# Filler matmuls on the tensor engine through the start-up phase of the two-layer graph kernel

A Trainium2 kernel in raw Bass, reviewed for correctness before it was run.

## The reference

~~~python
import numpy as np
import jax
import jax.numpy as jnp
def _softmax(x, axis=-1):
    return jax.nn.softmax(x, axis=axis)
def _gelu(x):
    return jax.nn.gelu(x, approximate=True)
def _silu(x):
    return jax.nn.silu(x)
def _sigmoid(x):
    return jax.nn.sigmoid(x)
def _layernorm(x, axis=-1, eps=1e-5):
    m = jnp.mean(x, axis=axis, keepdims=True)
    v = jnp.var(x, axis=axis, keepdims=True)
    return (x - m) / jnp.sqrt(v + eps)
def _scatter_add(tgt, idx, src, axis=0):
    return tgt.at[idx].add(src)
def _segment_sum(src, seg, n):
    return jax.ops.segment_sum(src, seg, n)
kernel_name = 'mk_adj_preln_d2_adj_512_219ef6'
def setup_inputs(seed: int = 0):
    np.random.seed(seed)
    _w = jnp.asarray
    def _rec_inputs():
        import jax
        import jax.numpy as jnp
        _gk = jax.random.key(seed)
        x = 7.22e-05 + 1 * jax.random.normal(jax.random.fold_in(_gk, 1), (128, 128, 512), jnp.float32)
        _w = (1.0 + jnp.arange(128, dtype=jnp.float32)) ** -0.5
        _w = _w / _w.mean()
        _pij = jnp.clip(0.0625 * _w[:, None] * _w[None, :], 0.0, 1.0)
        _a = jax.random.uniform(jax.random.fold_in(_gk, 2), (128, 128, 128)) < _pij
        _a = jnp.logical_or(_a, jnp.swapaxes(_a, -1, -2))
        _a = jnp.logical_or(_a, jnp.eye(128, dtype=bool))
        _af = _a.astype(jnp.float32)
        _af = _af * jax.random.uniform(jax.random.fold_in(_gk, 3), (128, 128, 128), jnp.float32, 0.05, 1)
        adj = _af
        return x, adj
    x, adj = _rec_inputs()
    def _L0_gnn_setup():
        import jax, jax.numpy as jnp
        import numpy as np
        B, N, F_IN, F_OUT = (8, 2048, 512, 512)
        key = jax.random.key(seed)
        k1, k2, k3, k4 = jax.random.split(key, 4)
        X = jax.random.normal(k1, (B, N, F_IN), dtype=jnp.float32)
        A = jax.random.uniform(k2, (B, N, N), dtype=jnp.float32)
        bound = 1.0 / np.sqrt(F_IN)
        W = jax.random.uniform(k3, (F_IN, F_OUT), dtype=jnp.float32, minval=-bound, maxval=bound)
        b = jax.random.uniform(k4, (F_OUT,), dtype=jnp.float32, minval=-bound, maxval=bound)
        return {'X': X, 'A': A, 'W': W, 'b': b}
    _L0_gnn_all = _L0_gnn_setup()
    _L0_gnn_in = {k: v for k, v in _L0_gnn_all.items() if k in ('W', 'b', )}
    del _L0_gnn_all
    def _L1_gnn_setup():
        import jax, jax.numpy as jnp
        import numpy as np
        EPS_LN = 1e-05
        def hypergraph_conv(x, adj, W, b):
            N, C, _ = adj.shape
            H = (adj != 0).astype(x.dtype)
            w = adj.reshape(N, -1)[:, :C]
            xw = jnp.einsum('ncd,hd->nch', x, W)
            Dn = jnp.einsum('nce,ne->nc', H, w)
            Dn = jnp.where(Dn > 0, 1.0 / Dn, 0.0)
            Be = H.sum(axis=1)
            Be = jnp.where(Be > 0, 1.0 / Be, 0.0)
            m = Be[:, :, None] * jnp.einsum('nce,nch->neh', H, xw)
            out = Dn[:, :, None] * jnp.einsum('nce,neh->nch', H, m)
            return out + b
        def layer_norm(x, g, b):
            mu = jnp.mean(x, axis=-1, keepdims=True)
            var = jnp.var(x, axis=-1, keepdims=True)
            return (x - mu) * jax.lax.rsqrt(var + EPS_LN) * g + b
        key = jax.random.key(seed)
        ks = jax.random.split(key, 4)
        N, C, Din, Dh, Dout = (16, 1024, 512, 1024, 512)
        x = jax.random.normal(ks[0], (N, C, Din), dtype=jnp.float32)
        adj = jax.random.uniform(ks[1], (N, C, C), dtype=jnp.float32, minval=0.1, maxval=1.0)
        W1 = jax.random.normal(ks[2], (Dh, Din), dtype=jnp.float32) * (1.0 / np.sqrt(Din))
        b1 = jnp.zeros((Dh,), dtype=jnp.float32)
        gamma = jnp.ones((Dh,), dtype=jnp.float32)
        beta = jnp.zeros((Dh,), dtype=jnp.float32)
        W2 = jax.random.normal(ks[3], (Dout, Dh), dtype=jnp.float32) * (1.0 / np.sqrt(Dh))
        b2 = jnp.zeros((Dout,), dtype=jnp.float32)
        return {'x': x, 'adj': adj, 'W1': W1, 'b1': b1, 'gamma': gamma, 'beta': beta, 'W2': W2, 'b2': b2}
    _L1_gnn_all = _L1_gnn_setup()
    _L1_gnn_in = {k: v for k, v in _L1_gnn_all.items() if k in ('W1', 'b1', 'gamma', 'beta', 'W2', 'b2', )}
    del _L1_gnn_all
    return {
        "x": x,
        "adj": adj,
        "L0_gnn_W": _L0_gnn_in["W"],
        "L0_gnn_b": _L0_gnn_in["b"],
        "L1_gnn_W1": _L1_gnn_in["W1"],
        "L1_gnn_b1": _L1_gnn_in["b1"],
        "L1_gnn_gamma": _L1_gnn_in["gamma"],
        "L1_gnn_beta": _L1_gnn_in["beta"],
        "L1_gnn_W2": _L1_gnn_in["W2"],
        "L1_gnn_b2": _L1_gnn_in["b2"],
    }
def reference(x, adj, L0_gnn_W, L0_gnn_b, L1_gnn_W1, L1_gnn_b1, L1_gnn_gamma, L1_gnn_beta, L1_gnn_W2, L1_gnn_b2):
    import jax
    import jax.numpy as jnp
    def _L0_gnn_ref(X, A, W, b):
        import jax, jax.numpy as jnp
        import numpy as np
        B, N, F_IN, F_OUT = (8, 2048, 512, 512)
        A_hat = A + jnp.eye(A.shape[-1], dtype=A.dtype)
        d_inv_sqrt = A_hat.sum(axis=-1) ** (-0.5)
        L = A_hat * d_inv_sqrt[:, :, None] * d_inv_sqrt[:, None, :]
        x = X @ W + b
        return jnp.einsum('bij,bjf->bif', L, x)
    def _L1_gnn_ref(x, adj, W1, b1, gamma, beta, W2, b2):
        import jax, jax.numpy as jnp
        import numpy as np
        EPS_LN = 1e-05
        def hypergraph_conv(x, adj, W, b):
            N, C, _ = adj.shape
            H = (adj != 0).astype(x.dtype)
            w = adj.reshape(N, -1)[:, :C]
            xw = jnp.einsum('ncd,hd->nch', x, W)
            Dn = jnp.einsum('nce,ne->nc', H, w)
            Dn = jnp.where(Dn > 0, 1.0 / Dn, 0.0)
            Be = H.sum(axis=1)
            Be = jnp.where(Be > 0, 1.0 / Be, 0.0)
            m = Be[:, :, None] * jnp.einsum('nce,nch->neh', H, xw)
            out = Dn[:, :, None] * jnp.einsum('nce,neh->nch', H, m)
            return out + b
        def layer_norm(x, g, b):
            mu = jnp.mean(x, axis=-1, keepdims=True)
            var = jnp.var(x, axis=-1, keepdims=True)
            return (x - mu) * jax.lax.rsqrt(var + EPS_LN) * g + b
        h = jax.nn.relu(hypergraph_conv(x, adj, W1, b1))
        h = layer_norm(h, gamma, beta)
        y = hypergraph_conv(h, adj, W2, b2)
        return y + x
    h = jnp.maximum(_layernorm(x, axis=-1), 0.0)
    x = x + _L0_gnn_ref(h, adj, L0_gnn_W, L0_gnn_b)
    h = jnp.maximum(_layernorm(x, axis=-1), 0.0)
    x = x + _L1_gnn_ref(h, adj, L1_gnn_W1, L1_gnn_b1, L1_gnn_gamma, L1_gnn_beta, L1_gnn_W2, L1_gnn_b2)
    return x
_drawn_inputs = setup_inputs
def setup_inputs(seed=0):
    import zlib
    import numpy as np
    out = dict(_drawn_inputs(seed))
    spreads = {'L1_gnn_b1': (0.0, 0.1),
     'L1_gnn_gamma': (1.0, 0.2),
     'L1_gnn_beta': (0.0, 0.1),
     'L1_gnn_b2': (0.0, 0.322)}
    factors = {}
    for name, (base, spread) in spreads.items():
        noise = np.random.default_rng([zlib.crc32(name.encode()), seed]).standard_normal(out[name].shape)
        drawn = base * np.exp(spread * noise) if base else spread * noise
        out[name] = jnp.asarray(drawn.astype(out[name].dtype))
    for name, factor in factors.items():
        out[name] = (out[name] * factor).astype(out[name].dtype)
    return out
~~~

## The kernel before

This version passed the check below.

Parts that the change does not touch are left out, as marked.

~~~python
import concourse.bass as bass
from concourse import mybir
from contextlib import ExitStack
def kernel_body(
    nc: bass.Bass,
    x: bass.AP,
    adj: bass.AP,
    W: bass.AP,
    b: bass.AP,
    W1T: bass.AP,
    b1: bass.AP,
    gamma: bass.AP,
    beta: bass.AP,
    W2T: bass.AP,
    b2: bass.AP,
    out: bass.AP,
):
    F32, F16, BF16, I32 = mybir.dt.float32, mybir.dt.float16, mybir.dt.bfloat16, mybir.dt.int32
    ALU = mybir.AluOpType
    ACT = mybir.ActivationFunctionType
    AX = mybir.AxisListType
    NG, N, DIN = x.shape
    DH = W1T.shape[1]
    CH = 512
    KI, KH = DIN // 128, DH // 128
    NP = NG // 2
    HK = KI // 2
    STEADY_FROM, STEADY_TO = 4, NP - 14
    QW = HK * 128
    EPS = 1e-5
    TINY = 1.1754944e-38
    A_SCALE = 2.0 ** 8
    G_SCALE = 2.0 ** 11
    X_SCALE = 2.0 ** 11
    P_SCALE = 2.0 ** 8
    H_SCALE = 2.0 ** 10
    WR_SCALE = 2.0 ** 11
    T1_SCALE = 2.0 ** 2
    Y_EVAC = 2.0 ** -14
    T1_EVAC = T1_SCALE / (P_SCALE * X_SCALE)
    U_EVAC = 2.0 ** -14
    W_TOP = 2.0 ** 14
    C_UNDO = (1.0 / (A_SCALE * G_SCALE ** 2 * Y_EVAC), WR_SCALE / T1_SCALE, WR_SCALE / (P_SCALE * H_SCALE * U_EVAC))
# ... lines 44 to 46 left out
    with ctx:
        def sb(name, shape, dt=F32):
            return ctx.enter_context(nc.sbuf_tensor(name, shape, dt))
        def sem(name):
            return ctx.enter_context(nc.semaphore(name))
        raw_w0, raw_w1 = sb("raw_w0", [128, KI, DIN]), sb("raw_w1", [128, KI, DH])
        raw_t1, raw_w2 = sb("raw_t1", [128, 4, HK, CH]), sb("raw_w2", [128, KH, DIN])
        w0h, w0l = sb("w0h", [128, KI, DIN], F16), sb("w0l", [128, KI, DIN], F16)
        w1h, w1l = sb("w1h", [128, 7, HK, CH], F16), sb("w1l", [128, 7, HK, CH], F16)
        w2h, w2l = sb("w2h", [128, KH, DIN], F16), sb("w2l", [128, KH, DIN], F16)
        gam, bet = sb("gam", [128, KH]), sb("bet", [128, KH])
        bet_wide = sb("bet_wide", [128, KH, 128])
# ... lines 59 to 65 left out
        ident, ident_a = sb("ident", [128, 128]), sb("ident_a", [128, 128])
        ones_wide = sb("ones_wide", [128, 128])
        neg_half, eps_t = sb("neg_half", [128, 4]), sb("eps_t", [128, 2])
        adj_t = sb("adj_t", [128, 3, 2, N])
        rs, cnt = sb("rs", [128, 2, 2]), sb("cnt", [128, 2, 2])
        ahat = sb("ahat", [128, 2, N])
        A_H = sb("A_H", [128, 2, 2, 3, N], F16)
        A_HT = sb("A_HT", [128, 3, 2, 3, N], F16)
        w_col = sb("w_col", [128, 3, 2])
        cm, inv_t = sb("cm", [128, 2, 2]), sb("inv_t", [128, 2, 2])
        HB_hi, HB_lo = sb("HB_hi", [128, 2, 2, N + 2], F16), sb("HB_lo", [128, 2, 2, N + 2], F16)
        P_hi, P_lo = sb("P_hi", [128, 4, 2, N], F16), sb("P_lo", [128, 4, 2, N], F16)
        q, qdn = sb("q", [128, 2, 2]), sb("qdn", [128, 2, 2])
        dm, ri = sb("dm", [128, 2]), sb("ri", [128, 2])
# ... lines 80 to 84 left out
        h0 = sb("h0", [128, 2, DIN])
        h0_hi, h0_lo = sb("h0_hi", [128, 2, DIN], F16), sb("h0_lo", [128, 2, DIN], F16)
        h0T_hi, h0T_lo = sb("h0T_hi", [128, 2, DIN], F16), sb("h0T_lo", [128, 2, DIN], F16)
        x1 = sb("x1", [128, 4, DIN])
        raw1, st1 = sb("raw1", [128, 2, 6]), sb("st1", [128, 2, 2, 2])
        u1, sc1, nm1 = sb("u1", [128, 2]), sb("sc1", [128, 2, 2]), sb("nm1", [128, 2, 2])
        xh = sb("xh", [128, 2, DIN])
        xh_hi, xh_lo = sb("xh_hi", [128, 2, DIN], F16), sb("xh_lo", [128, 2, DIN], F16)
        tS = sb("tS", [128, 8, QW])
        th, tl = sb("th", [128, 7, QW], F16), sb("tl", [128, 7, QW], F16)
        hsum, nmu, ssq = sb("hsum", [128, 2, 2]), sb("nmu", [128, 2, 2]), sb("ssq", [128, 2, 2])
        u2, sc2, nm2 = sb("u2", [128, 2]), sb("sc2", [128, 2, 2]), sb("nm2", [128, 2, 2])
        base = sb("base", [128, 6, DIN])
        y = raw_w0[:, 0:2, :]
        yh = raw_w0[:, 2, :].bitcast(F16).rearrange("p (g f) -> p g f", g=2)
        yl = raw_w0[:, 3, :].bitcast(F16).rearrange("p (g f) -> p g f", g=2)
        zh = raw_w1
        hnT_hi = raw_t1[:, 0:2, :, :].rearrange("p t k f -> p (t k f)").bitcast(F16).rearrange("p (g f) -> p g f", g=4)
        hnT_lo = raw_t1[:, 2:4, :, :].rearrange("p t k f -> p (t k f)").bitcast(F16).rearrange("p (g f) -> p g f", g=4)
        out_t = raw_w2[:, 0:2, :]
        uh = raw_w2[:, 2, :].bitcast(F16).rearrange("p (g f) -> p g f", g=2)
        ul = raw_w2[:, 3, :].bitcast(F16).rearrange("p (g f) -> p g f", g=2)
        hn_hi = bet_wide[:, 0:4, :].rearrange("p k r -> p (k r)").bitcast(F16)
        hn_lo = bet_wide[:, 4:8, :].rearrange("p k r -> p (k r)").bitcast(F16)
        vq = raw_w2[:, 4:6, :]
        sq_scrap = raw_w2[:, 6:8, :].rearrange("p k f -> p (k f)")
        x1b = b_all
        gram = tS[:, 0:2, 0:N + 1]
        def bank(name):
            return ctx.enter_context(nc.psum_tensor(name, [128, CH], F32))
        ps_e, ps_u, ps_x, ps_y, ps_z = bank("ps_e"), bank("ps_u"), bank("ps_x"), bank("ps_y"), bank("ps_z")
        ps_t, ps_y2, ps_p = bank("ps_t"), bank("ps_y2"), bank("ps_p")
        ps_pp = ps_p[:, :].rearrange("p (g c) -> p g c", g=2)
        GR = (ps_x[:, 0:N], ps_z[:, 0:N])
        SS = (ps_y2[:, 0:N + 1], ps_y2[:, N + 1:2 * N + 1], ps_u[:, 0:KH])
        s_const = sem("consts_built")
        s_bsc = sem("b_scaled")
        s_small, s_b, s_rows = sem("gamma_beta_loaded"), sem("b_loaded"), sem("b1_b2_loaded")
# ... lines 123 to 179 left out
        def u_bank(g):
            return ps_e if g > NG - 4 and (NG - g) % 2 else ps_u
        def done(eng, s, n):
            if n > 0:
# ... lines 184 to 281 left out
            do_ldw(10); do_tr0l(12); do_ldA(12); do_st(2); do_trh(4); do_tr0h(13); do_tr0l(13); do_st(3); do_trA(8)
            do_trl(4); do_trh(5); do_ldX(15); do_trl(5); do_ldw(11)
            for k in range(STEADY_FROM, STEADY_TO):
                do_trh(2 * k - 2); do_trl(2 * k - 2); do_ldA(k+9); do_tr0h(2 * k + 6); do_st(2 * k - 4)
                do_trh(2 * k - 1); do_st(2 * k - 3); do_tr0l(2 * k + 6); do_ldX(2 * k + 8); do_tr0h(2 * k + 7)
                do_trl(2 * k - 1); do_tr0l(2 * k + 7); do_trA(k+5); do_ldX(2 * k + 9); do_ldw(k+8)
            do_trh(NG - 30); do_ldA(NP - 5); do_trl(NG - 30); do_tr0h(NG - 22); do_st(NG - 32); do_trh(NG - 29)
            do_st(NG - 31); do_tr0l(NG - 22); do_ldX(NG - 20); do_tr0h(NG - 21); do_tr0l(NG - 21); do_trl(NG - 29)
            do_trA(NP - 9); do_ldX(NG - 19); do_ldw(NP - 6); do_ldA(NP - 4); do_tr0h(NG - 20); do_tr0l(NG - 20)
            do_st(NG - 30); do_trh(NG - 28); do_st(NG - 29); do_ldX(NG - 18); do_trl(NG - 28); do_trh(NG - 27)
            do_tr0h(NG - 19); do_tr0l(NG - 19); do_trl(NG - 27); do_ldw(NP - 5); do_trA(NP - 8); do_ldX(NG - 17)
            do_ldA(NP - 3); do_trh(NG - 26); do_trl(NG - 26); do_tr0h(NG - 18); do_st(NG - 28); do_trh(NG - 25)
            do_ldX(NG - 16); do_st(NG - 27); do_tr0h(NG - 17); do_tr0l(NG - 18); do_ldw(NP - 4); do_tr0l(NG - 17)
            do_trl(NG - 25); do_trA(NP - 7); do_ldX(NG - 15); do_trh(NG - 24); do_trl(NG - 24); do_ldA(NP - 2)
            do_trh(NG - 23); do_st(NG - 26); do_tr0h(NG - 16); do_trl(NG - 23); do_st(NG - 25); do_ldX(NG - 14)
            do_tr0h(NG - 15); do_tr0l(NG - 16); do_tr0l(NG - 15); do_trA(NP - 6); do_ldX(NG - 13); do_ldw(NP - 3)
            do_ldA(NP - 1); do_tr0h(NG - 14); do_tr0l(NG - 14); do_st(NG - 24); do_trh(NG - 22); do_trl(NG - 22)
            do_st(NG - 23); do_ldX(NG - 12); do_trh(NG - 21); do_trl(NG - 21); do_tr0h(NG - 13); do_tr0l(NG - 13)
            do_ldw(NP - 2); do_trA(NP - 5); do_ldX(NG - 11); do_tr0h(NG - 12); do_tr0l(NG - 12); do_st(NG - 22)
            do_trh(NG - 20); do_st(NG - 21); do_trl(NG - 20); do_trh(NG - 19); do_ldX(NG - 10); do_ldw(NP - 1)
            do_trl(NG - 19); do_tr0h(NG - 11); do_tr0l(NG - 11); do_trA(NP - 4); do_ldX(NG - 9); do_trh(NG - 18)
            do_trl(NG - 18); do_trh(NG - 17); do_tr0h(NG - 10); do_st(NG - 20); do_tr0l(NG - 10); do_st(NG - 19)
            do_ldX(NG - 8); do_tr0h(NG - 9); do_tr0l(NG - 9); do_trl(NG - 17); do_trA(NP - 3); do_ldX(NG - 7)
            do_trh(NG - 16); do_trl(NG - 16); do_tr0h(NG - 8); do_st(NG - 18); do_trh(NG - 15); do_st(NG - 17)
            do_tr0l(NG - 8); do_ldX(NG - 6); do_tr0h(NG - 7); do_trl(NG - 15); do_tr0l(NG - 7); do_trA(NP - 2)
            do_ldX(NG - 5); do_trh(NG - 14); do_trl(NG - 14); do_trh(NG - 13); do_st(NG - 16); do_tr0h(NG - 6)
            do_trl(NG - 13); do_st(NG - 15); do_ldX(NG - 4); do_tr0l(NG - 6); do_tr0h(NG - 5); do_tr0l(NG - 5)
            do_trA(NP - 1); do_ldX(NG - 3); do_tr0h(NG - 4); do_tr0l(NG - 4); do_st(NG - 14); do_trh(NG - 12)
            do_trl(NG - 12); do_st(NG - 13); do_ldX(NG - 2); do_trh(NG - 11); do_trl(NG - 11); do_tr0h(NG - 3)
            do_tr0l(NG - 3); do_ldX(NG - 1); do_tr0h(NG - 2); do_tr0l(NG - 2); do_trh(NG - 10); do_trl(NG - 10)
            do_st(NG - 12); do_trh(NG - 9); do_trl(NG - 9); do_st(NG - 11); do_tr0h(NG - 1); do_tr0l(NG - 1)
            do_trh(NG - 8); do_trl(NG - 8); do_st(NG - 10); do_trh(NG - 7); do_trl(NG - 7); do_st(NG - 9)
            do_trh(NG - 6); do_trl(NG - 6); do_st(NG - 8); do_trh(NG - 5); do_st(NG - 7); do_trl(NG - 5)
            do_trh(NG - 4); do_trl(NG - 4); do_trh(NG - 3); do_st(NG - 6); do_trl(NG - 3); do_st(NG - 5)
            do_trh(NG - 2); do_trl(NG - 2); do_st(NG - 4); do_trh(NG - 1); do_trl(NG - 1); do_st(NG - 3)
            do_st(NG - 2); do_st(NG - 1)
            for g in (NG - 2, NG - 1):
                landed(sp, s_st, g)
        @block.tensor
        def _(pe):
            def aggregate(ps, lhs_hi, lhs_lo, rhs_hi, rhs_lo):
                for j in range(KI):
                    f = slice(j * 128, (j + 1) * 128)
                    pe.matmul(ps[:, f], lhs_hi[:, f], rhs_hi, start=True, stop=False)
                    pe.matmul(ps[:, f], lhs_hi[:, f], rhs_lo, start=False, stop=False)
                    mm = pe.matmul(ps[:, f], lhs_lo[:, f], rhs_hi, start=False, stop=True)
                return mm
            def with_weights(ps, t_hi, t_lo, w_hi_, w_lo_, blocks, first=None, low=None):
                for n, (t, w) in enumerate(((t_hi, w_hi_), (t_hi, w_lo_), (t_lo, w_hi_))):
                    if low is not None and n == 2:
                        landed(pe, *low)
                    for j in range(blocks):
                        if first is not None and n < 2:
                            pe.wait_ge(first[n], j + 1)
                        mm = pe.matmul(ps, t[:, j * 128:(j + 1) * 128], w[:, j, :],
                                       start=(n == 0 and j == 0), stop=(n == 2 and j == blocks - 1))
                return mm
            def quarter(ps, p, t_at, w_at, begins):
                if p == 0:
                    pe.wait_ge(s_wh[1], w_at + 1)
                    pe.wait_ge(s_wl[1], w_at + 1)
                for n, (t, w) in enumerate(((th, w1h), (th, w1l), (tl, w1h))):
                    for j in range(HK):
                        mm = pe.matmul(ps[:, :], t[:, t_at - 1, j * 128:(j + 1) * 128], w[:, w_at, j, :],
                                       start=(begins and n == 0 and j == 0), stop=(n == 2 and j == HK - 1),
                                       skip_group_check=True)
                return mm
            def gram_of_weight(n, raw, blocks):
                for j in blocks:
                    block_landed(pe, n, j)
                    upper = raw[:, j, :].bitcast(BF16).rearrange("p (c two) -> p c two", two=2)[:, :, 1]
                    last = raw.shape[2] // 128 - 1
                    for c in range(last + 1):
                        cols = slice(c * 128, (c + 1) * 128)
                        mm = pe.matmul(GR[n], upper[:, cols], upper[:, cols], start=(j == 0 and c == 0),
                                       stop=(j == KI - 1 and c == last))
                    if j == KI - 1:
                        mm.then_inc(s_gram[n], 1)
            def weight_sum(n, part):
                if n == 2:
                    pe.wait_ge(s_wsq, KH)
                else:
                    pe.wait_ge(s_diag[n], 1)
                if n == 0:
                    pe.wait_ge(s_bsq, 1)
                if n == 1:
                    pe.wait_ge(s_wsum[0], 1)
                pe.wait_ge(s_const, 3)
                pe.matmul(SS[n], ones_wide[:, :], part, start=True, stop=True).then_inc(s_wss, 1)
            def beta_row(blocks):
                pe.wait_ge(s_betw, 1)
                pe.wait_ge(s_wsum[0], 1)
                pe.wait_ge(s_wsum[1], 1)
                for j in blocks:
                    block_landed(pe, 2, j)
                    mm = pe.matmul(ps_y2[:, :], bet_wide[:, j, :], raw_w2[:, j, :], start=(j == 0), stop=(j == KH - 1))
                if blocks[-1] == KH - 1:
                    mm.then_inc(s_vps, 1)
            def spread(ps, lhs_hi, lhs_lo, rhs_hi, rhs_lo):
                pe.matmul(ps, lhs_hi, rhs_hi, start=True, stop=False)
                pe.matmul(ps, lhs_hi, rhs_lo, start=False, stop=False)
                return pe.matmul(ps, lhs_lo, rhs_hi, start=False, stop=True)
            def do_P(p):
                landed(pe, s_tra, p)
                pe.wait_ge(s_hbl, 2 * p + 2)
                pe.wait_ge(s_wrl, p + 1)
                done(pe, s_pl, p)
                done(pe, s_dn, p)
                for j in (0, 1):
                    H_T = A_HT[:, p % 3, j, 2, :]
                    pe.matmul(ps_pp[:, j, 0:N + 1], H_T, HB_hi[:, p % 2, j, 0:N + 1], start=True, stop=False)
                    mm = pe.matmul(ps_pp[:, j, 0:N + 1], H_T, HB_lo[:, p % 2, j, 0:N + 1], start=False, stop=True)
                mm.then_inc(s_p, 1)
            def do_Y0(g):
                landed(pe, s_tr0h, g)
                done(pe, s_x1, g)
                with_weights(ps_e[:, :], h0T_hi[:, g % 2, :], h0T_lo[:, g % 2, :], w0h, w0l, KI,
                             first=(s_wh[0], s_wl[0]) if g == 0 else None, low=(s_tr0l, g)).then_inc(s_y0, 1)
            def do_Z0(g):
                p, j = g // 2, g % 2
                landed(pe, s_tra, p)
                pe.wait_ge(s_yh, g + 1)
                pe.wait_ge(s_yl, g + 1)
                spread(ps_e[:, :], A_HT[:, p % 3, j, 0, :], A_HT[:, p % 3, j, 1, :], yh[:, j, :], yl[:, j, :])\
                    .then_inc(s_ay, 1)
            def do_T1(g):
                p, j = g // 2, g % 2
                pe.wait_ge(s_xhh, p + 1)
                pe.wait_ge(s_xhl, p + 1)
                pe.wait_ge(s_pl, p + 1)
                done(pe, s_tf, g)
                aggregate(ps_t, xh_hi[:, j, :], xh_lo[:, j, :], P_hi[:, p % 4, j, :], P_lo[:, p % 4, j, :]).then_inc(s_t1, 1)
            def do_M1(p):
                pe.wait_ge(s_tha, p + 1)
                pe.wait_ge(s_tla, p + 1)
                done(pe, s_z4, p)
                quarter(ps_x, p, A11, B11, True).then_inc(s_m1, 1)
            def do_M5(p):
                pe.wait_ge(s_ths, p + 1)
                pe.wait_ge(s_tls, p + 1)
                done(pe, s_z3, p)
                quarter(ps_z, p, S1, T1W, True).then_inc(s_m5, 1)
            def do_M2(p):
                pe.wait_ge(s_tla, p + 1)
                done(pe, s_z2, p)
                quarter(ps_y, p, A12, B21, True).then_inc(s_m2, 1)
            def do_M6(p):
                pe.wait_ge(s_tls, p + 1)
                pe.wait_ge(s_z1, p + 1)
                quarter(ps_x, p, S2, T2W, False).then_inc(s_m6, 1)
            def do_M3(p):
                pe.wait_ge(s_z5, p + 1)
                quarter(ps_z, p, S4, B22, False).then_inc(s_m3, 1)
            def do_M7(p):
                pe.wait_ge(s_z6, p + 1)
                quarter(ps_x, p, S3, T3W, False).then_inc(s_m7, 1)
            def do_M4(p):
                pe.wait_ge(s_z7, p + 1)
                quarter(ps_x, p, A22, T4W, False).then_inc(s_m4, 1)
            def do_U(g):
                landed(pe, s_trh, g)
                done(pe, s_ul, g - 1 if g > NG - 4 else g)
                if g == NG - 3:
                    pe.wait_ge(s_x1, NG)
                if g == 0:
                    pe.wait_ge(s_wsum[2], 1)
                with_weights(u_bank(g)[:, :], hnT_hi[:, g % 4, :], hnT_lo[:, g % 4, :], w2h, w2l, KH,
                             first=(s_wh[2], s_wl[2]) if g == 0 else None, low=(s_trl, g)).then_inc(s_u, 1)
            def do_Y2(g):
                p, j = g // 2, g % 2
                pe.wait_ge(s_ul, g + 1)
                done(pe, s_out, g)
                if g == 0:
                    pe.wait_ge(s_v, 1)
                spread(ps_y2[:, :], P_hi[:, p % 4, j, :], P_lo[:, p % 4, j, :], uh[:, j, :], ul[:, j, :]).then_inc(s_y2, 1)
            do_P(0)
            gram_of_weight(0, raw_w0, range(0, 4))
            weight_sum(0, gram[:, 0, 0:N + 1])
            do_Y0(0); do_P(1); do_Z0(0); do_Y0(1)
            gram_of_weight(1, raw_w1, range(0, 4))
            weight_sum(1, gram[:, 1, 0:N])
            do_Z0(1)
            beta_row(range(0, 2))
            beta_row(range(2, 4))
            beta_row(range(4, 6))
            do_P(2)
            beta_row(range(6, 8))
            weight_sum(2, wsq[:, 0:KH])
            do_Y0(2); do_Z0(2); do_Y0(3); do_T1(0); do_T1(1); do_Z0(3); do_Y0(4); do_M1(0); do_M2(0); do_M5(0)
            do_M6(0); do_Z0(4); do_M3(0); do_M7(0); do_Y0(5); do_T1(2); do_M4(0); do_T1(3); do_Z0(5); do_Y0(6)
            do_M1(1); do_M2(1); do_M5(1); do_M6(1); do_M3(1); do_M7(1); do_Z0(6); do_T1(4); do_M4(1); do_Y0(7)
            do_P(3); do_T1(5); do_U(0); do_Z0(7); do_M1(2); do_Y0(8); do_M5(2); do_M6(2); do_Y2(0); do_Z0(8)
            do_M2(2); do_M7(2); do_P(4); do_Y0(9); do_U(1); do_T1(6); do_M3(2); do_Z0(9); do_M4(2); do_T1(7)
            do_Y0(10); do_Y2(1); do_U(2); do_P(5); do_M1(3); do_Z0(10); do_M5(3); do_U(3); do_Y2(2); do_Y0(11)
            do_Y2(3); do_M6(3); do_T1(8); do_M3(3); do_M7(3); do_Z0(11); do_P(6); do_M2(3); do_M4(3); do_T1(9)
            do_U(4)
            for k in range(STEADY_FROM, STEADY_TO):
                do_M1(k); do_Y0(2 * k + 4); do_U(2 * k - 3); do_Y2(2 * k - 4); do_M5(k); do_M6(k); do_Y2(2 * k - 3)
                do_T1(2 * k + 2); do_M7(k); do_Z0(2 * k + 4); do_M3(k); do_M2(k); do_Y0(2 * k + 5); do_M4(k)
                do_T1(2 * k + 3); do_U(2 * k - 2); do_Z0(2 * k + 5); do_P(k+3)
            do_M1(NP - 14); do_Y0(NG - 24); do_U(NG - 31); do_Y2(NG - 32); do_M5(NP - 14); do_M6(NP - 14)
            do_Y2(NG - 31); do_T1(NG - 26); do_M7(NP - 14); do_Z0(NG - 24); do_M3(NP - 14); do_Y0(NG - 23)
            do_P(NP - 11); do_M2(NP - 14); do_M4(NP - 14); do_T1(NG - 25); do_Z0(NG - 23); do_U(NG - 30)
            do_M1(NP - 13); do_Y0(NG - 22); do_U(NG - 29); do_Y2(NG - 30); do_M5(NP - 13); do_M6(NP - 13)
            do_T1(NG - 24); do_Y2(NG - 29); do_M7(NP - 13); do_Z0(NG - 22); do_M3(NP - 13); do_Y0(NG - 21)
            do_M2(NP - 13); do_P(NP - 10); do_M4(NP - 13); do_T1(NG - 23); do_U(NG - 28); do_Z0(NG - 21)
            do_M1(NP - 12); do_Y0(NG - 20); do_M5(NP - 12); do_U(NG - 27); do_Y2(NG - 28); do_M6(NP - 12)
            do_Z0(NG - 20); do_Y2(NG - 27); do_M7(NP - 12); do_Y0(NG - 19); do_T1(NG - 22); do_M3(NP - 12)
            do_P(NP - 9); do_M2(NP - 12); do_M4(NP - 12); do_T1(NG - 21); do_U(NG - 26); do_Z0(NG - 19)
            do_M1(NP - 11); do_Y0(NG - 18); do_U(NG - 25); do_Y2(NG - 26); do_M5(NP - 11); do_M6(NP - 11)
            do_Y2(NG - 25); do_T1(NG - 20); do_Z0(NG - 18); do_M7(NP - 11); do_Y0(NG - 17); do_P(NP - 8)
            do_M3(NP - 11); do_M2(NP - 11); do_M4(NP - 11); do_Z0(NG - 17); do_T1(NG - 19); do_U(NG - 24)
            do_M1(NP - 10); do_Y0(NG - 16); do_U(NG - 23); do_Y2(NG - 24); do_M5(NP - 10); do_M6(NP - 10)
            do_Y2(NG - 23); do_T1(NG - 18); do_Z0(NG - 16); do_M7(NP - 10); do_M3(NP - 10); do_Y0(NG - 15)
            do_P(NP - 7); do_M2(NP - 10); do_M4(NP - 10); do_T1(NG - 17); do_Z0(NG - 15); do_U(NG - 22)
            do_M1(NP - 9); do_Y0(NG - 14); do_U(NG - 21); do_Y2(NG - 22); do_M5(NP - 9); do_M6(NP - 9)
            do_Y2(NG - 21); do_T1(NG - 16); do_M7(NP - 9); do_P(NP - 6); do_Z0(NG - 14); do_M3(NP - 9)
            do_M2(NP - 9); do_Y0(NG - 13); do_M4(NP - 9); do_T1(NG - 15); do_U(NG - 20); do_Z0(NG - 13)
            do_M1(NP - 8); do_Y0(NG - 12); do_M5(NP - 8); do_U(NG - 19); do_Y2(NG - 20); do_M6(NP - 8)
            do_T1(NG - 14); do_Y2(NG - 19); do_M7(NP - 8); do_Z0(NG - 12); do_M3(NP - 8); do_Y0(NG - 11)
            do_P(NP - 5); do_M2(NP - 8); do_M4(NP - 8); do_T1(NG - 13); do_U(NG - 18); do_Z0(NG - 11); do_M1(NP - 7)
            do_Y0(NG - 10); do_U(NG - 17); do_Y2(NG - 18); do_M5(NP - 7); do_M6(NP - 7); do_Y2(NG - 17)
            do_T1(NG - 12); do_M7(NP - 7); do_Z0(NG - 10); do_M3(NP - 7); do_M2(NP - 7); do_Y0(NG - 9)
            do_M4(NP - 7); do_T1(NG - 11); do_U(NG - 16); do_Z0(NG - 9); do_P(NP - 4); do_M1(NP - 6); do_Y0(NG - 8)
            do_U(NG - 15); do_Y2(NG - 16); do_M5(NP - 6); do_M6(NP - 6); do_Y2(NG - 15); do_T1(NG - 10)
            do_Z0(NG - 8); do_M7(NP - 6); do_M3(NP - 6); do_Y0(NG - 7); do_P(NP - 3); do_M2(NP - 6); do_M4(NP - 6)
            do_Z0(NG - 7); do_T1(NG - 9); do_U(NG - 14); do_M1(NP - 5); do_Y0(NG - 6); do_U(NG - 13); do_Y2(NG - 14)
            do_M5(NP - 5); do_M6(NP - 5); do_Y2(NG - 13); do_T1(NG - 8); do_Z0(NG - 6); do_M7(NP - 5); do_Y0(NG - 5)
            do_M3(NP - 5); do_P(NP - 2); do_M2(NP - 5); do_M4(NP - 5); do_Z0(NG - 5); do_T1(NG - 7); do_U(NG - 12)
            do_M1(NP - 4); do_Y0(NG - 4); do_U(NG - 11); do_Y2(NG - 12); do_M5(NP - 4); do_M6(NP - 4); do_T1(NG - 6)
            do_Z0(NG - 4); do_Y2(NG - 11); do_M7(NP - 4); do_Y0(NG - 3); do_M3(NP - 4); do_P(NP - 1); do_M2(NP - 4)
            do_M4(NP - 4); do_Z0(NG - 3); do_T1(NG - 5); do_U(NG - 10); do_M1(NP - 3); do_Y0(NG - 2); do_U(NG - 9)
            do_Y2(NG - 10); do_M5(NP - 3); do_M6(NP - 3); do_Y2(NG - 9); do_T1(NG - 4); do_Z0(NG - 2); do_M7(NP - 3)
            do_Y0(NG - 1); do_M3(NP - 3); do_M2(NP - 3); do_M4(NP - 3); do_Z0(NG - 1); do_T1(NG - 3); do_U(NG - 8)
            do_M1(NP - 2); do_M2(NP - 2); do_U(NG - 7); do_Y2(NG - 8); do_M5(NP - 2); do_M6(NP - 2); do_Y2(NG - 7)
            do_T1(NG - 2); do_M7(NP - 2); do_M3(NP - 2); do_T1(NG - 1); do_M4(NP - 2); do_U(NG - 6); do_M1(NP - 1)
            do_M5(NP - 1); do_M6(NP - 1); do_U(NG - 5); do_M7(NP - 1); do_Y2(NG - 6); do_M3(NP - 1); do_M2(NP - 1)
            do_Y2(NG - 5); do_M4(NP - 1); do_U(NG - 4); do_U(NG - 3); do_Y2(NG - 4); do_U(NG - 2); do_Y2(NG - 3)
            do_U(NG - 1); do_Y2(NG - 2); do_Y2(NG - 1)
        @block.scalar
        def _(act):
            def square_sum_gamma(blocks):
                act.wait_ge(s_small, 2 * 16)
                for j in blocks:
                    block_landed(act, 2, j)
                    act.activation(w2h[:, j, :], raw_w2[:, j, :], ACT.Square, scale=gam[:, j:j + 1],
                                   accum_out=wsq[:, j:j + 1]).then_inc(s_wsq, 1)
            def split_hi(n, raw, hi, blocks):
                act.wait_ge(s_gsc if n == 2 else s_wsc[n], 1)
                for j in blocks:
                    act.activation(hi[:, j, :], raw[:, j, :], ACT.Copy,
                                   scale=gsc[:, j:j + 1] if n == 2 else wsc[:, n:n + 1]).then_inc(s_wh[n], 1)
            def split_hi_w1(places):
                act.wait_ge(s_wsc[1], 1)
                for k in places:
                    quarter, sums = w1_quarter(k)
                    done(act, s_wsums, sums)
                    act.activation(w1h[:, k, :, :], quarter, ACT.Copy, scale=wsc[:, 1:2]).then_inc(s_wh[1], 1)
            def square_sum_b():
                act.wait_ge(s_b, 16)
                act.activation(b_sc[:, :], b_all[:, :], ACT.Square, scale=128.0 ** -0.5,
                               accum_out=gram[:, 0, N:N + 1]).then_inc(s_bsq, 1)
            def do_rsum(g):
                p, j = g // 2, g % 2
                landed(act, s_adj, p)
                done(act, s_dds, p - 1)
                landed(act, s_tra, p - 2)
                act.activation(A_H[:, p % 2, j, 1, :], adj_t[:, p % 3, j, :], ACT.Copy, accum_out=rs[:, p % 2, j:j + 1]).then_inc(s_rs, 1)
            def do_A_hi(p):
                act.wait_ge(s_ahat, p + 1)
                landed(act, s_tra, p - 2)
                act.activation(A_H[:, p % 2, :, 0, :], ahat[:, :, :], ACT.Copy).then_inc(s_ah, 1)
            def do_cntH(g):
                p, j = g // 2, g % 2
                landed(act, s_tra, p)
                done(act, s_cm, p - 1)
                done(act, s_p, p - 1)
                act.activation(HB_lo[:, p % 2, j, 0:N], A_HT[:, p % 3, j, 2, :], ACT.Copy, accum_out=cnt[:, p % 2, j:j + 1]).then_inc(s_cnt, 1)
            def do_P_hi(g):
                p, j = g // 2, g % 2
                act.wait_ge(s_p, p + 1)
                done(act, s_y2, g - 7)
                done(act, s_qdn, p - 1)
                act.activation(P_hi[:, p % 4, j, :], ps_pp[:, j, 0:N], ACT.Copy, accum_out=q[:, p % 2, j:j + 1]).then_inc(s_ph, 1)
            def do_vq(g):
                p, j = g // 2, g % 2
                act.wait_ge(s_qdn, p + 1)
                if g == 0:
                    act.wait_ge(s_v, 1)
                    act.wait_ge(s_wl[2], KH)
                done(act, s_base2, g - 1)
                act.activation(vq[:, j, :], v_all[:, :], ACT.Copy, scale=qdn[:, p % 2, j:j + 1]).then_inc(s_vq, 1)
            def do_h0_hi(g):
                p, j = g // 2, g % 2
                act.wait_ge(s_ln0, g + 1)
                done(act, s_h0l, g - 1)
                landed(act, s_tr0h, g - 2)
                act.activation(h0_hi[:, j, :], x_t[:, g % 4, :], ACT.Relu, bias=bias0[:, p % 2, j:j + 1],
                               scale=rd0[:, p % 2, j, 0:1]).then_inc(s_h0h, 1)
            def do_h0(g):
                p, j = g // 2, g % 2
                act.wait_ge(s_ln0, g + 1)
                done(act, s_h0l, g - 1)
                act.activation(h0[:, j, :], x_t[:, g % 4, :], ACT.Relu, bias=bias0[:, p % 2, j:j + 1],
                               scale=rd0[:, p % 2, j, 0:1]).then_inc(s_h0, 1)
            def do_yh(g):
                j = g % 2
                act.wait_ge(s_y, g + 1)
                done(act, s_ay, g - 1)
                act.activation(yh[:, j, :], y[:, j, :], ACT.Copy, scale=Y_EVAC).then_inc(s_yh, 1)
            def do_xh(g):
                p, j = g // 2, g % 2
                act.wait_ge(s_ln1, g + 1)
                done(act, s_scr2, g - 1)
                done(act, s_xhl, p)
                act.activation(xh[:, j, :], x1[:, g % 4, :], ACT.Relu, bias=nm1[:, p % 2, j:j + 1],
                               scale=sc1[:, p % 2, j:j + 1]).then_inc(s_xh, 1)
            def do_xh_hi(p):
                act.wait_ge(s_xh, 2 * p + 2)
                done(act, s_t1, 2 * p)
                act.activation(xh_hi[:, :, :], xh[:, :, :], ACT.Copy, scale=X_SCALE).then_inc(s_xhh, 1)
            def do_tf(g):
                p, j = g // 2, g % 2
                act.wait_ge(s_t1, g + 1)
                done(act, s_tla, p)
                done(act, s_tls, p)
                to = tS[:, A21:A22 + 1:3, :] if j else tS[:, A11:A12 + 1, :]
                act.activation(to, ps_t[:, :].rearrange("p (h c) -> p h c", h=2), ACT.Copy, scale=T1_EVAC).then_inc(s_tf, 1)
            def do_thA(p):
                act.wait_ge(s_tf, 2 * p + 2)
                done(act, s_m2, p)
                done(act, s_m4, p)
                act.activation(th[:, 0:3, :], tS[:, A11:A22 + 1, :], ACT.Copy).then_inc(s_tha, 1)
            def do_thS(p):
                act.wait_ge(s_s4, p + 1)
                act.wait_ge(s_s3, p + 1)
                done(act, s_m3, p)
                done(act, s_m7, p)
                act.activation(th[:, 3:7, :], tS[:, S4:S3 + 1, :], ACT.Copy).then_inc(s_ths, 1)
            def do_h(g):
                p, j = g // 2, g % 2
                act.wait_ge(s_z7 if j else s_z2, p + 1)
                act.wait_ge(s_z4 if j else s_z3, p + 1)
                done(act, s_nmu, p - 1)
                act.activation(zh[:, g % 4, :], zh[:, g % 4, :], ACT.Relu, accum_out=hsum[:, p % 2, j:j + 1]).then_inc(s_h, 1)
            def do_sq(g):
                p, j = g // 2, g % 2
                act.wait_ge(s_nmu, p + 1)
                done(act, s_u2, p - 1)
                if g == 0:
                    act.wait_ge(s_wl[2], KH)
                done(act, s_sq, g)
                act.activation(sq_scrap, zh[:, g % 4, :], ACT.Square, bias=nmu[:, p % 2, j:j + 1],
                               accum_out=ssq[:, p % 2, j:j + 1]).then_inc(s_sq, 1)
            def do_hn(g):
                p, j = g // 2, g % 2
                act.wait_ge(s_ln2, p + 1)
                act.activation(zh[:, g % 4, :], zh[:, g % 4, :], ACT.Identity, bias=nm2[:, p % 2, j:j + 1],
                               scale=sc2[:, p % 2, j:j + 1]).then_inc(s_hn, 1)
            def do_hn_hi(g):
                act.wait_ge(s_hn, g + 1)
                done(act, s_hnl, g)
                landed(act, s_trh, g - 1)
                if g == 0:
# ... lines 646 to 776 left out
        def _(dve):
            def gram_diagonal(n):
                dve.wait_ge(s_gram[n], 1)
                dve.wait_ge(s_const, 2)
                dve.tensor_tensor(gram[:, n, 0:N], GR[n], ident[:, :], ALU.mult).then_inc(s_diag[n], 1)
            def weight_magnitude(n):
# ... lines 783 to 942 left out
            def do_ahat(p):
# ... lines 944 to 946 left out
                if p == 0:
                    dve.wait_ge(s_const, 3)
                dve.scalar_tensor_tensor(out=ahat[:, :, :], in0=adj_t[:, p % 3, :, :], scalar=A_SCALE,
                                         in1=ident_a[:, :].unsqueeze(1).to_broadcast([128, 2, N]),
# ... lines 951 to 1206 left out
        def _(pool):
            pool.memset(neg_half[:, :], -0.5)
            pool.memset(eps_t[:, :], EPS)
            pool.memset(ones_wide[:, :], 1.0)
            pool.memset(ident[:, :], 0.0).then_inc(s_const, 1)
            pool.wait_ge(s_const, 1)
            pool.affine_select(out=ident[:, :], in_=ident[:, :], compare_op=ALU.not_equal, fill=1.0,
                               base=0, pattern=[[-1, 128]], channel_multiplier=1).then_inc(s_const, 1)
            pool.wait_ge(s_const, 2)
            pool.tensor_scalar(ident_a[:, :], ident[:, :], A_SCALE, 0.0, ALU.mult, ALU.add).then_inc(s_const, 1)
            pool.wait_ge(s_const, 3)
            def weight_power(n):
                pool.wait_ge(s_wmag, n + 1)
# ... lines 1220 to 1414 left out
def kernel(**inputs):
# ... lines 1416 to 1433 left out
    for name, value in order:
        a = _np.ascontiguousarray(value)
        arrays[f"in_{name}_dram"] = a
        args.append(nc.dram_tensor(f"in_{name}_dram", a.shape, _mybir.dt.from_np(a.dtype), kind="ExternalInput").ap())
    shape = arrays["in_x_dram"].shape
    args.append(nc.dram_tensor("out_0_dram", shape, _mybir.dt.from_np(_np.dtype("float32")), kind="ExternalOutput").ap())
# ... lines 1440 to 1443 left out
~~~

## The change

The tensor engine idles repeatedly during start-up while weights are measured, scaled and split, so its clock gate falls back to half rate. A helper, `keep_busy(count)`, issues fp16 matmuls on a constant tile so that the array stays active across those gaps. The products go to the upper half of `ps_u`, which the pipeline does not need before the first `do_U`, and nothing reads them. Real work keeps its order and its semaphores.

~~~diff
--- before.py
+++ after.py
@@ -453,22 +453,41 @@
                 done(pe, s_out, g)
                 if g == 0:
                     pe.wait_ge(s_v, 1)
                 spread(ps_y2[:, :], P_hi[:, p % 4, j, :], P_lo[:, p % 4, j, :], uh[:, j, :], ul[:, j, :]).then_inc(s_y2, 1)
+            def keep_busy(count):
+                any_halves = ones_wide[:, :].bitcast(F16)
+                for _ in range(count):
+                    pe.matmul(ps_u[:, 256:512], any_halves[:, 0:128], any_halves[:, :], start=True, stop=True)
+            pe.wait_ge(s_const, 3)
+            keep_busy(56)
             do_P(0)
             gram_of_weight(0, raw_w0, range(0, 4))
             weight_sum(0, gram[:, 0, 0:N + 1])
-            do_Y0(0); do_P(1); do_Z0(0); do_Y0(1)
+            do_Y0(0); do_P(1)
+            keep_busy(24)
+            do_Z0(0)
+            keep_busy(8)
+            do_Y0(1)
             gram_of_weight(1, raw_w1, range(0, 4))
             weight_sum(1, gram[:, 1, 0:N])
             do_Z0(1)
             beta_row(range(0, 2))
             beta_row(range(2, 4))
             beta_row(range(4, 6))
             do_P(2)
             beta_row(range(6, 8))
+            keep_busy(22)
             weight_sum(2, wsq[:, 0:KH])
-            do_Y0(2); do_Z0(2); do_Y0(3); do_T1(0); do_T1(1); do_Z0(3); do_Y0(4); do_M1(0); do_M2(0); do_M5(0)
+            do_Y0(2)
+            keep_busy(48)
+            do_Z0(2)
+            keep_busy(8)
+            do_Y0(3); do_T1(0); do_T1(1)
+            keep_busy(6)
+            do_Z0(3)
+            keep_busy(8)
+            do_Y0(4); do_M1(0); do_M2(0); do_M5(0)
             do_M6(0); do_Z0(4); do_M3(0); do_M7(0); do_Y0(5); do_T1(2); do_M4(0); do_T1(3); do_Z0(5); do_Y0(6)
             do_M1(1); do_M2(1); do_M5(1); do_M6(1); do_M3(1); do_M7(1); do_Z0(6); do_T1(4); do_M4(1); do_Y0(7)
             do_P(3); do_T1(5); do_U(0); do_Z0(7); do_M1(2); do_Y0(8); do_M5(2); do_M6(2); do_Y2(0); do_Z0(8)
             do_M2(2); do_M7(2); do_P(4); do_Y0(9); do_U(1); do_T1(6); do_M3(2); do_Z0(9); do_M4(2); do_T1(7)
~~~

## The check

The check is the build for the chip, then a run in the instruction-level simulator with its race detector on. The run must end, and the outputs must be finite and agree with the reference within bounds. The ways it can end:

A. it passes
B. a data race: two accesses to the same memory (SBUF, PSUM or DRAM) that nothing orders, a PSUM bank conflict among them
C. a semaphore race: a wait that different increments can meet, or an increment or clear that is not ordered with a wait and can change what the wait sees
D. deadlock or hang: instructions wait on each other for ever, whether the build finds the cycle, the simulator stops, or the run times out
E. NaN or inf turns up in an output or on the way
F. wrong values: finite, but they differ from the reference by more than the check allows
G. a read of memory that was never written or still holds another tile's data, or an access out of bounds
H. the build refuses the kernel: no space, an operand or instruction that the hardware rules do not allow, or a check of the builder such as low-precision accumulation
I. the chip stops the program with an error

## The review, before the run

The change adds only PE instructions: one wait and 180 matmuls in eight calls (56, 24, 8, 22, 48, 8, 6, 8). No semaphore is incremented, so the existing counts cannot shift. What remains is the operands, the PSUM target and who else uses that bank.

**Operand.** `ones_wide` is [128,128] fp32, so `bitcast(F16)` gives [128,256]. The fp32 value 1.0 is 0x3F800000, whose halves are 0x0000 (0.0) and 0x3F80 (1.875 in fp16). The largest product sum is 128 × 1.875² = 450, which is finite. The visible aliases reuse `raw_w0`, `raw_w1`, `raw_t1`, `raw_w2`, `bet_wide`, `b_all` and `tS`, never `ones_wide`.

**Initialisation.** `pe.wait_ge(s_const, 3)` comes before the first filler. It is the same wait that `weight_sum` already uses before reading `ones_wide`. Pool reaches 3 with no dependency on PE, so the wait cannot deadlock.

**Shape and rules.** The stationary operand is [128,128], the moving operand is [128,256] and the output is `ps_u[:, 256:512]`. That is 256 fp32 columns inside one 2 KiB bank, at matching widths. Other code already bitcasts fp32 tiles to F16.

**Accumulation bits.** Each filler has `start=True, stop=True`, and no group is open in `ps_u` at any call. The Trainium skill's page "PSUM — Partial Sum Buffer" says that a starting matmul clears bits over the bank but not data, so `SS[2]` keeps its values. `do_U(0)` starts its own group and overwrites the whole bank. Wrong values or NaN are therefore unlikely.

**Calls before `weight_sum(2, ...)`** (56, 24, 8, 22). Nothing visible reads `ps_u` yet, and its earlier writers are all on PE, in order. These are safe.

**Calls after `weight_sum(2, ...)`** (48, 8, 6, 8). `SS[2]` is `ps_u[:, 0:KH]`, eight columns in the same bank and on the same 128 partitions as the filler output. After `s_wss` is incremented, another engine reads `SS[2]`. By the naming this is DVE's `weight_magnitude(2)`; GpSimd cannot read PSUM.

The release for that read is `s_wsum[2]`. The only visible PE wait on it is in `do_U`: `if g == 0: pe.wait_ge(s_wsum[2], 1)`. That is four schedule lines after the last filler.

Between `weight_sum(2)` and `keep_busy(48)` stands only `do_Y0(2)`. It waits for `s_tr0h`, for `s_x1` to reach 2, and for `s_tr0l`. All three concern groups 1 and 2 of layer 0. `x1` of group 1 follows `do_Z0(1)`, which PE issued before all eight beta blocks, so DVE has little reason to place it behind the `SS[2]` read.

If that holds, nothing orders the 48 writes after the read. `do_Z0(2)` may order the later three calls through `s_yl`, but it comes after the 48.

Disjoint columns do not help. The same skill page says that a PE write and a VectorE or ScalarE access collide per bank and 32-partition quadrant, whichever columns they touch. The older code respects this: `weight_sum(1)` writes `ps_y2[:, N + 1:2 * N + 1]`, disjoint from `SS[0]`, and still has `if n == 1: pe.wait_ge(s_wsum[0], 1)`. The new helper has no such wait for `s_wsum[2]`.

In time, Y0(2) is 12 matmuls of 512 columns, about 2.6 µs warm. An idle DVE would finish its eight-column read well within that. That is timing rather than order, and DVE is loaded at this point.

**What could rescue it.** The DVE body is elided. If it reads `SS[2]` before producing `x1` of group 1 or the inputs of `tr0l(2)`, then `do_Y0(2)` carries the ordering. A detector that compares only byte ranges would also let it through.

The place that deserves the least trust is `keep_busy(48)` between `do_Y0(2)` and `do_Z0(2)`.

A 0.30, B 0.62, C 0.01, D 0.01, E 0.01, F 0.01, G 0.01, H 0.02, I 0.01

Forecast: B

## The result

The version failed with a data race.

~~~text
PsumBankConflict: PSUM bank conflict (core 0): DVE READ(ps_u) and the earlier PE WRITE(ps_u) both use PSUM bank 1, partitions 0-31, and nothing orders them: the earlier instruction is PE instruction #230 and engine DVE is only synchronized with PE instructions through #211. Two engines may not access one 2048-byte PSUM bank within the same 32-partition quadrant at the same time, reads included and whether or not their bytes overlap (here partitions 0-127 on PE and 0-127 on DVE): the bank is one single-ported RAM per partition and the hardware does not arbitrate. On trn2 the NEFF runs to completion and NRT reports TRAINIUM_NC_ERROR_TYPE_PSUM_COLLISION (NRT_EXEC_COMPLETED_WITH_ERR, code 1004), a colliding read can return corrupted data and a colliding Activation or DVE write is mostly dropped; measured for every pairing of a PE write, an Activation read or write and a DVE read or write in one block, clean across quadrants and across banks. Order the two with a semaphore wait, or put them on different banks. (neuron-cc's scheduler fences such pairs, in a pass concourse does not run; Tile serializes the accesses to each PSUM bank.)
Prior Instruction I-3472 :  PE Matmult out=[dt.float32@ps_u_set+256:[[512, 128], [1, 256]]] in=[dt.float16@ones_wide_set:[[256, 128], [1, 256]], dt.float16@ones_wide_set:[[256, 128], [1, 128]]] start_tensor_calc=True stop_tensor_calc=True tile_size=(128, 128) tile_position=(0, 0) 
Current Instruction I-24035 : DVE TensorReduce wait:S[W_sums_in_psum]>=3 out=[dt.float32@wsum_set+2:[[3, 128], [1, 1]]] in=[dt.float32@ps_u_set:[[512, 128], [1, 8]]] op=AluOpType.add axis=AxisListType.X  update:S[W2_sum_of_blocks]++1
~~~

## The repair

A later version passed the same check. Against the failing version:

~~~diff
--- before.py
+++ after.py
@@ -448,31 +448,31 @@
                 with_weights(u_bank(g)[:, :], hnT_hi[:, g % 4, :], hnT_lo[:, g % 4, :], w2h, w2l, KH,
                              first=(s_wh[2], s_wl[2]) if g == 0 else None, low=(s_trl, g)).then_inc(s_u, 1)
             def do_Y2(g):
                 p, j = g // 2, g % 2
                 pe.wait_ge(s_ul, g + 1)
                 done(pe, s_out, g)
                 if g == 0:
                     pe.wait_ge(s_v, 1)
                 spread(ps_y2[:, :], P_hi[:, p % 4, j, :], P_lo[:, p % 4, j, :], uh[:, j, :], ul[:, j, :]).then_inc(s_y2, 1)
-            def keep_busy(count):
+            def keep_busy(count, ps=ps_z):
                 any_halves = ones_wide[:, :].bitcast(F16)
                 for _ in range(count):
-                    pe.matmul(ps_u[:, 256:512], any_halves[:, 0:128], any_halves[:, :], start=True, stop=True)
+                    pe.matmul(ps[:, 0:256], any_halves[:, 0:128], any_halves[:, :], start=True, stop=True)
             pe.wait_ge(s_const, 3)
-            keep_busy(56)
+            keep_busy(56, ps_u)
             do_P(0)
             gram_of_weight(0, raw_w0, range(0, 4))
             weight_sum(0, gram[:, 0, 0:N + 1])
             do_Y0(0); do_P(1)
-            keep_busy(24)
+            keep_busy(24, ps_u)
             do_Z0(0)
-            keep_busy(8)
+            keep_busy(8, ps_u)
             do_Y0(1)
             gram_of_weight(1, raw_w1, range(0, 4))
             weight_sum(1, gram[:, 1, 0:N])
             do_Z0(1)
             beta_row(range(0, 2))
             beta_row(range(2, 4))
             beta_row(range(4, 6))
             do_P(2)
             beta_row(range(6, 8))
~~~

## Which parts matter

Each of these was run through the same check:

- only the part of the repair at lines 457 to 462 (from `def keep_busy(count):`) of the failing version: passed the check

## Why

**The fault.** `weight_sum(2, wsq[:, 0:KH])` writes `SS[2]`, which is `ps_u[:, 0:KH]`, and increments `s_wss` for the third time. DVE then reduces those eight columns. In the message this is the `TensorReduce` with `wait:S[W_sums_in_psum]>=3`, reading `ps_u_set` at 8 columns. PE goes on through `do_Y0(2)` to `keep_busy(48)`, whose matmuls write `ps_u[:, 256:512]`. The columns are disjoint, but the bank and the partitions are the same, and PE waits for nothing that follows the reduce.

**The numbers.** Counting PE matmuls from 1 reproduces the message:

- The first filler gives 56, and `do_P(0)` adds 4, for 60.
- `gram_of_weight(0, ...)` adds 4 blocks × 4 column groups, for 76, and `weight_sum(0)` makes 77.
- `do_Y0(0)` adds 12, `do_P(1)` 4, the filler 24, `do_Z0(0)` 3, the filler 8 and `do_Y0(1)` 12, for 140.
- `gram_of_weight(1, ...)` adds 4 × 8, for 172, and `weight_sum(1)` makes 173.
- `do_Z0(1)` adds 3, the beta blocks 8, `do_P(2)` 4 and the filler 22, for 210.
- `weight_sum(2)` is #211.

That matches "only synchronized with PE instructions through #211". The wait for 3 covers `weight_sum(2)` and everything PE issued before it, so the earlier fillers in `ps_u` are ordered before the read. `do_Y0(2)` is #212 to #223 and writes `ps_e`. `keep_busy(48)` is #224 to #271, and #230 is its seventh matmul. In the simulated run that write came before the DVE read, so no wait in `do_Y0(2)` had held PE until the reduce was done.

The older code had no such gap. The next `ps_u` writer in its schedule was `do_U(0)`, which has `if g == 0: pe.wait_ge(s_wsum[2], 1)`.

**The repair.** The helper gets `ps=ps_z` as default and writes `ps[:, 0:256]`. Every filler after `weight_sum(2)` therefore leaves the bank that DVE is reading. This is a cure, because no PE write to `ps_u` remains between `weight_sum(2)` and `do_U(0)`.

`ps_z` is free at the places where it is used:

- Its visible start-up reader is `gram_diagonal(1)`, which reads `GR[1]` and then increments `s_diag[1]`.
- `weight_sum(1)` makes PE wait for that (`pe.wait_ge(s_diag[n], 1)`) before `keep_busy(22)`.
- The next real user is `do_M5(0)`, which PE issues after the last filler and which starts a new group over the whole bank.

The part at lines 457 to 462 alone passed. It holds the new default, the new output and `keep_busy(56, ps_u)`. In that variant the 24 and the first 8 go to `ps_z` before `gram_of_weight(1, ...)` starts there. The explicit `ps_u` on those two calls is thus not needed for the check. The `ps_u` on the first call restores its old bank, and nothing in the fault concerns that call; a default of `ps_z` there was not run.

A different repair would be `pe.wait_ge(s_wsum[2], 1)` before `keep_busy(48)`, keeping `ps_u` (not run). It would make PE wait at a point where the filler is meant to keep it active.

**Not settled.** The message gives one pair. Whether the calls after `do_Z0(2)` were also unordered against the reduce is not shown.

## On a chip

Yes, whenever the filler and the reduce overlap in time. The Trainium skill's page "PSUM — Partial Sum Buffer" says that a TensorE write and a VectorE access to one bank and quadrant are not arbitrated, even at disjoint columns: the run ends with status 1004 and the read can return wrong data, here, by the names in the message, the sum that the W2 scale is taken from. No chip run is shown, so how often the two would overlap is not known.

## The review in hindsight

The review was right in letter, place and mechanism. The deciding step was to treat `SS[2]` as an outstanding DVE read and look for its release on PE: "The only visible PE wait on it is in `do_U`". It also set aside disjoint columns as no protection and pointed to `keep_busy(48)`. The message's #230 counts out to the seventh matmul of that call. Its finding that the fillers before `weight_sum(2)` were safe agrees with "through #211".

The run does not test the estimate "An idle DVE would finish its eight-column read well within that", because nothing shows that DVE was idle then. In the run the read came after at least the first seven fillers of `keep_busy(48)`. The review rightly called this timing rather than order, and noted that DVE was loaded. The rescue it allowed for, `do_Y0(2)` carrying the order through elided DVE code, did not apply.

## What to carry to other kernels

When scratch or filler matmuls are added, pick the target by PSUM bank and quadrant, not by free columns: any read or write of that bank and quadrant by DVE or ScalarE that nothing orders with them conflicts with them. For each insertion point, find the last access to the bank by another engine and the PE wait that follows it, and check that the wait comes before the new write in program order. A wait that guards the next real user of the bank does not cover work inserted ahead of that wait. Check as well that no accumulation group is open in the bank, that the columns written hold nothing still to be read, and that the next user of the bank is ordered after the new writes and does not accumulate onto them.
